# A change to a kernel

A Trainium2 kernel in raw Bass. Each change is traced through the code before it is run; then its result is given, and at the end why.

## The inputs

The reference program's inputs, by name, type and shape:

~~~text
r_item_emb_d128: float32 [2048, 128]
r_item_id: int32 [2048]
r_likes_level: int32 [2048]
r_views_level: int32 [2048]
r_item_seq: int32 [2048, 50]
L0_rec_item_table: float32 [91718, 128]
L0_rec_cate_table: float32 [11, 128]
L0_rec_mm_w: float32 [128, 128]
L0_rec_mm_b: float32 [128]
L0_rec_mm_ln_g: float32 [128]
L0_rec_mm_ln_b: float32 [128]
L0_rec_aw1: float32 [512, 64]
L0_rec_ab1: float32 [64]
L0_rec_aw2: float32 [64, 1]
L0_rec_ab2: float32 [1]
L0_rec_se_w1: float32 [5, 2]
L0_rec_se_b1: float32 [2]
L0_rec_se_w2: float32 [2, 5]
L0_rec_se_b2: float32 [5]
L0_rec_bil_W: float32 [4, 128, 128]
L0_rec_cross_K: float32 [2, 1920, 1920]
L0_rec_cross_bias: float32 [2, 1920]
L0_rec_w1: float32 [1920, 512]
L0_rec_b1: float32 [512]
L0_rec_ln1g: float32 [512]
L0_rec_ln1b: float32 [512]
L0_rec_w2: float32 [512, 256]
L0_rec_b2: float32 [256]
L0_rec_ln2g: float32 [256]
L0_rec_ln2b: float32 [256]
L0_rec_w3: float32 [256, 1]
L0_rec_b3: float32 [1]
~~~

## The kernel

This version passes the check below. Parts that the changes do not touch are left out, as marked.

~~~python
from contextlib import ExitStack
import concourse.bass as bass
from concourse import mybir
ALU = mybir.AluOpType
ACT = mybir.ActivationFunctionType
AX = mybir.AxisListType
F32 = mybir.dt.float32
F32R = mybir.dt.float32r
I32 = mybir.dt.int32
P = 128
EMB = 128
SEQ = 50
# ... lines 13 to 19 stand in the diff
NB = TPC * P
GRP = 10
SUB = 5
NG = SEQ // GRP
KG = 5
UNITS = FEATS // KG
# ... lines 26 to 32 stand in the diff
H2 = 256
RING = 4
WRING = 6
LOOK = RING - 1
FINAL = 9
SBUFS = 3
BANKS = 3
# ... lines 40 to 42 left out
DMA = 16
ROWS = {}
_at = 0
for _name, _n in (("mm_b", EMB), ("mm_g", EMB), ("mm_lb", EMB), ("ab1", HID), ("aw2", HID), ("b1", H1),
                  ("b2", H2), ("se_w1", 2 * FIELDS), ("se_b1", 2), ("se_w2", 2 * FIELDS), ("se_b2", FIELDS),
# ... lines 48 to 54 left out
for _name, _n in (("g1", 4), ("lb1", 4), ("g2", 2), ("lb2", 2), ("w3", 2 * TPC * TPC), ("cb", 2 * FEATS), ("ab1t", 1), ("aw2h", 2)):
# ... lines 56 to 58 left out
BLOCKS = 2 * FEATS * UNITS
STREAM = BLOCKS + FEATS
STEPS = 2 * FEATS
# ... lines 62 to 69 left out
        self.layer, self.n = (None, None) if chunk is None else divmod(k, FEATS)
# ... lines 71 to 75 left out
def make_plan():
# ... lines 77 to 84 left out
    for c in range(1, CHUNKS):
        at = open_steps + STEPS * (c - 1)
# ... lines 87 to 91 left out
        s, last = ks[0], ks[-1]
# ... lines 93 to 107 left out
def build(nc, idx_d, table_d, cate_d, embT_d, rows_d, cols_d, mmw_d, aw1_d, bil_d, kx_d, w1_d, w2_d, out_d, ntiles):
    assert sum(TILES) == ntiles
    with ExitStack() as ctx:
# ... lines 111 to 114 left out
        def sem(name):
            return ctx.enter_context(nc.semaphore(name))
        dnn_d = nc.dram_tensor("dnn_scratch", (ntiles, P, FEATS, P), F32, kind="Internal").ap()
        img_d = nc.dram_tensor("img_scratch", (ntiles, P, EMB), F32, kind="Internal").ap()
        xps = ps("xps", [P, BANKS + 1, 512])
        FCB = BANKS
        mps = xps[:, FCB, :]
# ... lines 122 to 128 left out
        tps2 = spare[:, 0:SUB * P]
# ... lines 130 to 132 left out
        x1f = sb("x1f", [P, TPC, FEATS, P])
        x0f = sb("x0f", [P, TPC, FEATS, P])
        assert nc.sbuf_base == x_at + 8 * TPC * FEATS * P
        X1l = nc.alloc_sbuf_tensor_at("X1l", [P, TPC, FEATS, P], F32R, offset=x_at)
        X0l = nc.alloc_sbuf_tensor_at("X0l", [P, TPC, FEATS, P], F32R, offset=x_at + 4 * TPC * FEATS * P)
        X0h = sb("X0h", [P, TPC, FEATS, P], F32R)
        X1h = sb("X1h", [P, TPC, FEATS, P], F32R)
        raw_at = -(-nc.sbuf_base // 32) * 32
        raw = sb("raw", [P, WRING, KG * P])
# ... lines 142 to 161 left out
        cb = tiny[:, 0:2]
# ... lines 163 to 181 left out
        dn = sb("dn", [P, TPC * H1 // P, P])
# ... lines 183 to 198 left out
        bil = sb("bil", [P, 4, EMB])
# ... lines 200 to 209 left out
        def col(name, k, n=1):
            a, _ = COLS[name]
            return cols[:, a + k:a + k + n]
# ... lines 213 to 229 left out
        raw_landed = [sem(f"raw_landed{i}") for i in range(WRING)]
        w_free = sem("w_free")
        x1_free = sem("x1_free")
        rows_landed = [sem(f"rows_landed{i}") for i in range(2)]
        split_free = sem("split_free")
        hi_done = sem("hi_done")
# ... lines 236 to 239 left out
        x_ready = sem("x_ready")
        x0_free = sem("x0_free")
        bank_free = sem("bank_free")
        mm_done = sem("mm_done")
# ... lines 244 to 250 stand in the diff
        S_free = sem("S_free")
        tp_ready = sem("tp_ready")
        tp_free = sem("tp_free")
# ... lines 254 to 264 left out
        scaled = sem("scaled")
# ... lines 266 to 279 left out
        dn_full = sem("dn_full")
# ... lines 281 to 291 left out
        TOTAL = CHUNKS * STREAM
# ... lines 293 to 296 left out
        ENDING = TOTAL - FINAL
# ... lines 298 to 302 left out
        def raw_slot(w):
            return w % WRING
# ... lines 305 to 308 left out
        def by_tile(x, c):
            return x.rearrange("p (t b) -> p t b", b=P)[:, 0:TILES[c], :]
# ... lines 311 to 321 left out
        def _(sp):
            sp.dma_start(idx_all[:, 0, :], idx_d[:, 0, :]).then_inc(idx_first, DMA)
            sp.dma_start(idx_all[:, 1:ntiles, :], idx_d[:, 1:ntiles, :]).then_inc(idx_in, DMA)
            sp.dma_start(dn[:].rearrange("p f b -> p (f b)"), embT_d).then_inc(img_in, DMA)
            sp.dma_start(mmw, mmw_d).then_inc(img_in, DMA)
            sp.dma_start(img_rows.rearrange("p q n -> p (q n)"), rows_d[:, 0:IMG_ROWS]).then_inc(img_in, DMA)
            sp.dma_start(rows[:], rows_d[:, IMG_ROWS:NROWS]).then_inc(consts_in, DMA)
            sp.dma_start(cols[:], cols_d).then_inc(consts_in, DMA)
            sp.dma_start(aw1, aw1_d.rearrange("(q p) n -> p q n", p=P)).then_inc(consts_in, DMA)
            sp.dma_start(bil[:], bil_d.rearrange("i d e -> d i e")).then_inc(late_in, DMA)
            sp.dma_start(w2[:], w2_d.rearrange("(k p) n -> p k n", p=P)).then_inc(late_in, DMA)
# ... lines 333 to 335 left out
            for w in range(ENDING):
                if w == TOTAL - STREAM + 2 * WRING:
                    sp.wait_ge(e_done, 1)
                    for f in range(ENDING, TOTAL):
                        sp.dma_start(final_slot(raw_final, f), source(f)).then_inc(final_landed, DMA)
                if w >= WRING:
                    sp.wait_ge(w_free, 1).then_inc(w_free, -1)
                src = source(w)
                sp.dma_start(raw[:, raw_slot(w), 0:width(w)], src).then_inc(raw_landed[raw_slot(w)], DMA)
            sp.wait_ge(out_stored, CHUNKS * DMA)
        @block.gpsimd
        def _(pool):
# ... lines 348 to 351 left out
            pool.wait_ge(idx_first, DMA)
            def gather(dst, table, t, s, landed):
# ... lines 354 to 356 left out
                ).then_inc(landed, DMA)
# ... lines 358 to 364 left out
            for t in range(ntiles):
                for g, (first, n) in enumerate(groups(t)):
                    if g == 2 and t + 1 < ntiles and t != LAST:
                        if t == 0:
                            pool.wait_ge(idx_in, DMA)
# ... lines 370 to 375 left out
                    for s in range(2 * n):
                        gather(e[:, first + s, :], table_d, t, first + s, there)
                        if t >= AHEAD and (s + 1) % SUB == 0:
                            pool.wait_ge(there, count - (GRP - s - 1) * DMA)
# ... lines 380 to 384 left out
        def _(pe):
            mm = nc.tensor.matmul
            def images():
                pe.wait_ge(img_in, 3 * DMA)
# ... lines 389 to 410 left out
            def hidden(shared=True, n=SUB):
                pe.wait_ge(te_ready, 1).then_inc(te_ready, -1)
                for a, b in ((0, 512), (512, SUB * P)) if n == SUB else ((0, n * P),):
                    if a and shared:
                        pe.wait_ge(hscore_free, 1).then_inc(hscore_free, -1)
                    for u in range(2):
                        last = mm(hsum[u * HID:(u + 1) * HID, a:b], A12[:], eT[:, u, a:b], start=True, stop=False)
                    if b == n * P:
                        last.then_inc(eT_free, 2)
                    for u in range(2):
                        last = mm(hsum[u * HID:(u + 1) * HID, a:b], A3[:], teT[:, u, a:b], start=False, stop=True)
                last.then_inc(h_ready, 1)
            def score(to=hscore, n=SUB):
                pe.wait_ge(hid_ready, 1).then_inc(hid_ready, -1)
                for s in range(n):
                    last = mm(to[:, 2 * s:2 * s + 2], hidT[:, s * P:(s + 1) * P], col("aw2h", 0, 2), start=True, stop=True)
                last.then_inc(score_ready, 1)
            def head_share(t):
# ... lines 429 to 431 left out
                mm(mps[:, P:2 * P], A02[:], tT[:, par, :], start=True, stop=True)
                mm(mps[:, 2 * P:2 * P + 1], tT[:, par, :], avec[:], start=True, stop=True).then_inc(m_ready, 1)
            def tail_turn2(t):
                pe.wait_ge(se_ready, 1).then_inc(se_ready, -1)
                pe.wait_ge(tp2_free, 1).then_inc(tp2_free, -1)
                for f in range(FIELDS):
                    last = nc.tensor.transpose(tps2[:, f * P:(f + 1) * P], S[:, t % SBUFS, f, :], ident[:])
                last.then_inc(tp2_ready, 1)
            def tail_turn(t):
                pe.wait_ge(se_ready, 1).then_inc(se_ready, -1)
                pe.wait_ge(tp_free, 1).then_inc(tp_free, -1)
# ... lines 443 to 455 stand in the diff
                if kg == 0:
                    pe.wait_ge(bank_free, 1).then_inc(bank_free, -1)
                w = c * STREAM + (layer * FEATS + n) * UNITS + kg
                low = raw_slot(w)
                pe.wait_ge(w_ready, 1).then_inc(w_ready, -1)
                for i in range(KG):
                    k = kg * KG + i
                    if n == 0:
                        pe.wait_ge(x_ready, 1).then_inc(x_ready, -1)
                    wh, wl = Wh[:, split_slot(w), i * P:(i + 1) * P], Wl[:, low, i * P:(i + 1) * P]
                    m0 = mm(out, wh, Xh[:, 0:T, k, :], start=(k == 0), stop=False)
                    m1 = mm(out, wh, Xl[:, 0:T, k, :], start=False, stop=False)
                    m2 = mm(out, wl, Xh[:, 0:T, k, :], start=False, stop=(k == FEATS - 1))
                    if i == 0:
                        m0.then_inc(split_free, 1)
                        if c and layer == 0 and n == 0 and kg == 0:
                            m1.then_inc(x0_free, 1)
                        if w:
                            m2.then_inc(w_free, 1)
                if kg == UNITS - 1:
                    m2.then_inc(mm_done, 1)
            def final_products(b):
                T = TILES[-1]
                for f in range(FINAL):
                    k = FEATS - FINAL + f
                    if b == 0:
                        pe.wait_ge(final_ready, 1).then_inc(final_ready, -1)
                        pe.wait_ge(x_ready, 1).then_inc(x_ready, -1)
                    w = ENDING + f
                    out, xh, xl = xps[:, b, :], X0h[:, b, k, :], X0l[:, b, k, :]
                    mm(out, xh, final_slot(hi_final, w), start=False, stop=False)
                    mm(out, xh, final_slot(lo_final, w), start=False, stop=False)
                    last = mm(out, xl, final_slot(hi_final, w), start=False, stop=(k == FEATS - 1))
                    if k == FEATS - 1:
                        last.then_inc(mm_done, 1)
                    if f == 0 and b > 1:
                        fc_w2(b - 2, b - 2)
# ... lines 493 to 498 stand in the diff
                whole = FEATS - FINAL if c == CHUNKS - 1 else FEATS
                for k, b in [(k, b) for k in range(whole) for b in tiles]:
                    if b == 0:
                        pe.wait_ge(w_ready, 1).then_inc(w_ready, -1)
                        pe.wait_ge(x_ready, 1).then_inc(x_ready, -1)
                    if k == 0 and b < BANKS:
                        pe.wait_ge(bank_free, 1).then_inc(bank_free, -1)
                    elif k == 0:
                        pe.wait_ge(bank4_free, 1).then_inc(bank4_free, -1)
                    w = c * STREAM + BLOCKS + k
                    s, low = split_slot(w), raw_slot(w)
                    out = xps[:, b, :]
                    xh, xl = X0h[:, b, k, :], X0l[:, b, k, :]
                    m0 = mm(out, xh, Wh[:, s, 0:H1], start=(k == 0), stop=False)
                    m1 = mm(out, xh, Wl[:, low, 0:H1], start=False, stop=False)
                    m2 = mm(out, xl, Wh[:, s, 0:H1], start=False, stop=(k == FEATS - 1))
                    if b == 0:
                        m0.then_inc(split_free, 1)
                        if c + 1 < CHUNKS and k:
                            m1.then_inc(x0_free, 1)
                    if b == 1:
                        m0.then_inc(w_free, 1)
                    if k == FEATS - 1 and b == 0:
                        m2.then_inc(mm_done, 1)
                if c + 1 < CHUNKS:
                    m2.then_inc(mm_done, 1)
                for b in range(T, BANKS):
                    pe.wait_ge(bank_free, 1).then_inc(bank_free, -1)
# ... lines 527 to 533 left out
            def fc_w2(j, bank=FCB):
# ... lines 535 to 537 left out
                for k in range(H1 // P):
                    last = mm(xps[:, bank, 0:H2], h1_T(j)[:, k, :], w2[:, k, :], start=(k == 0), stop=(k == H1 // P - 1))
                last.then_inc(fmm_ready, 1)
            def fc_turn2(js, bank=FCB):
# ... lines 542 to 544 left out
                for k in range(H2 // P):
                    for i, j in enumerate(js):
                        at = (len(js) * k + i) * P
                        last = nc.tensor.transpose(xps[:, bank, at:at + P], h2(j)[:, k * P:(k + 1) * P], ident[:])
                last.then_inc(fT_ready, 1)
            def fc_w3(T):
                pe.wait_ge(bank4_free, 1).then_inc(bank4_free, -1)
                for js in pairs(T):
                    pe.wait_ge(g_ready, 1).then_inc(g_ready, -1)
                    for j in js:
                        for k in range(H2 // P):
                            last = mm(mps[0:T, 0:P], col("w3", (k * TPC + j) * TPC, T), g2T([j], k)[:, 0, :],
                                      start=(j == 0 and k == 0), stop=(j == T - 1 and k == H2 // P - 1))
                last.then_inc(logits_ready, 1)
            def opening_step(p):
                if p.summed:
                    pe.wait_ge(hscore_free, 1).then_inc(hscore_free, -1)
                    score(hscore2, groups(p.summed[0])[p.summed[1]][1])
# ... lines 563 to 569 stand in the diff
                    transposes(*p.grp, 0)
                    transposes2(*p.grp, p.swing is not None)
                elif p.swing is not None:
                    head_turn()
                if p.share is not None:
                    head_share(p.share)
            def step(p):
                T, k = p.fc, p.k
                products(p.chunk, p.layer, p.n, 0)
                if T and 2 <= k < T + 2:
                    fc_turn1(k - 2)
# ... lines 581 to 587 stand in the diff
                if p.grp:
                    transposes(*p.grp, 1)
                elif p.swing is not None:
# ... lines 591 to 597 left out
                products(p.chunk, p.layer, p.n, 2)
                if T and 2 <= k < T + 2:
                    fc_w2(k - 2)
                if p.share is not None:
# ... lines 602 to 604 left out
                if p.lift is not None:
                    tail_turn(p.lift)
# ... lines 607 to 609 left out
            for p in opening:
                if p.lift == 0:
                    pe.wait_ge(late_in, 2 * DMA)
# ... lines 613 to 630 left out
        def _(act):
            af = nc.scalar.activation
            def done(ins):
                link(act, act_done, ins)
            def images():
                act.wait_ge(img_var, 1).then_inc(img_var, -1)
                af(img_sd, img_mv[:, :, 1], ACT.Sqrt, bias=eps[:]).then_inc(img_sd_ready, 1)
                act.wait_ge(img_norm, 1).then_inc(img_norm, -1)
                flat = dn[:].rearrange("p t n -> p (t n)")
                af(flat, flat, ACT.Gelu).then_inc(img_gelu, 1)
                act.wait_ge(img_gelu, 1).then_inc(img_gelu, -1)
                act.dma_start(img_d.rearrange("t p n -> p t n"), dn[:]).then_inc(img_stored, DMA)
                act.wait_ge(img_stored, DMA)
            def head_fetch(t):
                b = t % SBUFS
                act.dma_start(S[:, b, 3, :], img_d[t]).then_inc(img_landed[b], DMA)
# ... lines 647 to 652 left out
            def copy_eT2(swing, n):
                act.wait_ge(tp2_ready, 1).then_inc(tp2_ready, -1)
                act.wait_ge(eT_free, 1).then_inc(eT_free, -1)
                if swing is not None:
                    af(tT[:, swing % 2, :], gps2, ACT.Copy).then_inc(tT_ready, 1)
                done(af(eT[:, 1, 0:n * P], tps2[:, 0:n * P], ACT.Copy))
                act.sem_inc(tp2_free, 1)
                act.sem_inc(eT_ready, 1)
            def copy_tT(t):
                act.wait_ge(tp_ready, 1).then_inc(tp_ready, -1)
                done(af(tT[:, t % 2, :], gps, ACT.Copy))
                act.sem_inc(tp_free, 1)
                act.sem_inc(tT_ready, 1)
            def exps(t, g):
                first, n = groups(t)[g]
                act.wait_ge(sc_ready, 1).then_inc(sc_ready, -1)
                if g:
                    af(corr[:, g:g + 1], nmax[:, g - 1:g], ACT.Exp, scale=-1.0, bias=nmax[:, g:g + 1])
                done(af(pw[:, g % 2, 0:2 * n], sc[:, first:first + 2 * n], ACT.Exp, bias=nmax[:, g:g + 1], accum_out=gsum[:, g:g + 1]))
                act.sem_inc(p_ready, 1)
            def weigh(t, g):
                first, n = groups(t)[g]
                for s in range(2 * n):
                    x = e[:, first + s, :]
                    last = af(x, x, ACT.Copy, scale=pw[:, g % 2, s:s + 1])
                last.then_inc(weighed, 1)
            def tail_gate():
# ... lines 680 to 692 stand in the diff
                    done(af(dn[:, 0:FIELDS, :].rearrange("p s b -> p (s b)"), tps, ACT.Copy))
                    act.sem_inc(tp_free, 1)
                act.sem_inc(S_free, 1)
                act.sem_inc(seT_ready, 1)
# ... lines 697 to 712 stand in the diff
                if w == ENDING:
                    act.wait_ge(final_landed, FINAL * DMA)
                af(final_slot(hi_final, w), final_slot(raw_final, w), ACT.Copy).then_inc(hi_done, 1)
            def rows_load(c):
                act.wait_ge(x1_free, 1).then_inc(x1_free, -1)
                act.wait_ge(dnn_stored, DMA * (BASE[c] + TILES[c] - TILES[0]))
                for i, (a, b) in enumerate(LOADS):
                    act.dma_start(x1f[:, 0:TILES[c], a:b, :],
                                  dnn_d[BASE[c]:BASE[c] + TILES[c], :, a:b, :].rearrange("t p f b -> p t f b")).then_inc(rows_landed[i], DMA)
            def r_hi(c, k):
                for i, (a, _) in enumerate(LOADS):
                    if k == a:
                        act.wait_ge(rows_landed[i], c * DMA)
                act.wait_ge(x0_free, 1).then_inc(x0_free, -1)
                T = TILES[c]
                af(X0h[:, 0:T, k, :], x1f[:, 0:T, k, :], ACT.Copy).then_inc(hi_done, 1)
            def x_hi(c, layer, n):
                act.wait_ge(xnew_ready, 1).then_inc(xnew_ready, -1)
                Xh = X1h if layer == 0 else X0h
                af(Xh[:, 0:TILES[c], n, :], fresh(c, layer, n), ACT.Copy).then_inc(xhi_done, 1)
            def fc_sd(T):
                act.wait_ge(fvar_ready, 1).then_inc(fvar_ready, -1)
                af(fsd[:, 0:T], fmv[:, 0:T, 1], ACT.Sqrt, bias=eps[:]).then_inc(fsd_ready, 1)
            def fc_sd1(j):
                act.wait_ge(fvar_ready, 1).then_inc(fvar_ready, -1)
                af(fsd[:, j:j + 1], fmv[:, j, 1:2], ACT.Sqrt, bias=eps[:]).then_inc(fsd_ready, 1)
            def fc_gelu1(j, bank=FCB):
                act.wait_ge(fT_ready, 1).then_inc(fT_ready, -1)
                for k in range(H1 // P):
                    last = af(h1_T(j)[:, k, :], xps[:, bank, k * P:(k + 1) * P], ACT.Gelu, scale=col("g1", k), bias=col("lb1", k))
# ... lines 743 to 746 left out
            def fc_gelu2(js, bank=FCB):
                act.wait_ge(fT_ready, 1).then_inc(fT_ready, -1)
                n = len(js)
                for k in range(H2 // P):
                    last = af(g2T(js, k), xps[:, bank, n * k * P:n * (k + 1) * P].rearrange("p (t b) -> p t b", t=n),
                              ACT.Gelu, scale=col("g2", k), bias=col("lb2", k))
# ... lines 753 to 756 left out
            def fc_exp(c):
                T = TILES[c]
                act.wait_ge(logits_ready, 1).then_inc(logits_ready, -1)
                if c:
                    act.wait_ge(out_stored, c * DMA)
                done(af(probs[0:T, :], mps[0:T, 0:P], ACT.Exp, scale=-1.0, bias=neg_b3[0:T, :]))
                act.sem_inc(bank4_free, 1)
                act.sem_inc(lexp_ready, 1)
            def fc_out(c):
                act.wait_ge(probs_ready, 1).then_inc(probs_ready, -1)
                act.dma_start(out_d[BASE[c]:BASE[c] + TILES[c], :], probs[0:TILES[c], :]).then_inc(out_stored, DMA)
# ... lines 768 to 774 stand in the diff
                    head_fetch(p.fetch)
# ... lines 776 to 782 stand in the diff
                    copy_eT2(p.swing, n)
                elif p.swing is not None:
                    copy_tT(p.swing)
                if p.summed:
                    exps(*p.summed)
# ... lines 788 to 795 stand in the diff
                    r_hi(c, FEATS - 1)
                if T and k == T + 6:
# ... lines 798 to 800 left out
                if p.pair is not None:
                    tail_copy(p.pair)
                unit(c, 3 * k)
                if p.fetch is not None:
                    head_fetch(p.fetch)
# ... lines 806 to 812 stand in the diff
                if p.gate is not None:
                    tail_gate()
# ... lines 815 to 819 left out
                elif p.swing is not None:
# ... lines 821 to 826 left out
                if p.pair is not None:
                    tail_store(p.pair)
                if T and k in (1, T + 2):
                    fc_sd(T)
# ... lines 831 to 837 stand in the diff
                            final_hi(f)
                    else:
# ... lines 840 to 846 left out
            act.sem_inc(eT_free, 2)
            act.wait_ge(consts_ok, 1).then_inc(consts_ok, -1)
# ... lines 849 to 857 stand in the diff
                w1_stage(c)
            T = TILES[-1]
# ... lines 860 to 879 left out
        def _(dve):
            v = nc.vector
            def done(ins):
                link(dve, dve_done, ins)
            def images():
# ... lines 885 to 902 left out
                v.tensor_tensor(dn[:], dn[:], wide(2), ALU.add).then_inc(img_norm, 1)
            def head_aim(t):
                par, b = t % 2, t % SBUFS
                dve.wait_ge(img_landed[b], (t // SBUFS + 1) * DMA)
                dve.wait_ge(feat_landed[b], (t // SBUFS + 1) * (3 * DMA))
# ... lines 908 to 924 left out
            def times_target(t, n=SUB):
                par = t % 2
                dve.wait_ge(eT_ready, 2).then_inc(eT_ready, -2)
                if n == SUB:
                    v.tensor_tensor(teT[:].rearrange("p u (s b) -> p (u s) b", b=P), eT[:].rearrange("p u (s b) -> p (u s) b", b=P),
                                    tT[:, par:par + 1, :].to_broadcast([P, GRP, P]), ALU.mult).then_inc(te_ready, 1)
# ... lines 931 to 941 left out
            def softmax_max(t, g, scores=hscore):
# ... lines 943 to 952 left out
                v.tensor_scalar(nmax[:, g:g + 1], gmax[:], -1.0, before, ALU.mult, ALU.min).then_inc(sc_ready, 1)
# ... lines 954 to 962 left out
            def history(t, g):
# ... lines 964 to 968 left out
                done(v.tensor_reduce(hist[:] if g else acc[:, par, :], x, AX.X, ALU.add))
                dve.sem_inc(e_free, 1)
                if g:
                    done(v.scalar_tensor_tensor(out=acc[:, par, :], in0=acc[:, par, :], scalar=corr[:, g:g + 1],
                                                in1=hist[:], op0=ALU.mult, op1=ALU.add))
            def tail_fold(t):
                b = t % SBUFS
                done(v.tensor_scalar(S[:, b, 4, :], acc[:, t % 2, :], rinv[:], None, ALU.mult))
                done(v.tensor_reduce(z5[:, FIELDS - 1:FIELDS], S[:, b, FIELDS - 1, :], AX.X, ALU.add))
                last_w1 = row("se_w1").rearrange("p (j f) -> p j f", j=2)[:, :, FIELDS - 1]
                done(v.scalar_tensor_tensor(out=se2[:], in0=last_w1, scalar=z5[:, FIELDS - 1:FIELDS], in1=separt[:, t % 2, :],
                                            op0=ALU.mult, op1=ALU.add))
                w2v = row("se_w2").rearrange("p (f j) -> p f j", j=2)
                done(v.scalar_tensor_tensor(out=se10[:].rearrange("p (f j) -> p f j", j=2),
                                            in0=se2[:].rearrange("p (o j) -> p o j", o=1).to_broadcast([P, FIELDS, 2]),
                                            scalar=0.0, in1=w2v, op0=ALU.max, op1=ALU.mult))
                done(v.tensor_reduce(g5[:], se10[:].rearrange("p (f j) -> p f j", j=2), AX.X, ALU.add))
                done(v.tensor_tensor(g5[:], g5[:], row("se_b2"), ALU.add))
                dve.sem_inc(gate_ready, 1)
            def tail_gate_apply(t):
                b = t % SBUFS
                dve.wait_ge(gexp_ready, 1).then_inc(gexp_ready, -1)
                done(v.tensor_scalar(g5[:], g5[:], 1.0, None, ALU.add))
                done(v.reciprocal(g5[:], g5[:]))
# ... lines 993 to 1022 stand in the diff
                v.tensor_tensor(Wl[:, rs, 0:n], raw[:, rs, 0:n], Wh[:, slot, 0:n].bitcast(F32),
                                ALU.subtract).then_inc(lo_done, 1)
            def final_lo(w):
                dve.wait_ge(hi_done, 1).then_inc(hi_done, -1)
                v.tensor_tensor(final_slot(lo_final, w), final_slot(raw_final, w), final_slot(hi_final, w).bitcast(F32),
                                ALU.subtract).then_inc(final_ready, 1)
            def w_out():
                dve.wait_ge(lo_done, 1).then_inc(lo_done, -1)
                dve.sem_inc(w_ready, 1)
            def r_lo(c, k):
                T = TILES[c]
# ... lines 1034 to 1049 stand in the diff
                if layer == 1:
                    done(v.tensor_tensor(xn, xn, X1h[:, 0:T, n, :].bitcast(F32), ALU.add))
                    done(v.tensor_tensor(xn, xn, X1l[:, 0:T, n, :].bitcast(F32), ALU.add))
                dve.sem_inc(xnew_ready, 1)
# ... lines 1054 to 1068 stand in the diff
                done(v.bn_aggr(fmv[:, j, :], fstats[:]))
            def fc_rstd(T):
                dve.wait_ge(fsd_ready, 1).then_inc(fsd_ready, -1)
                done(v.reciprocal(frstd[:, 0:T], fsd[:, 0:T]))
            def fc_norm(j, x):
                return v.tensor_scalar(x, x, fmv[:, j, 0:1], frstd[:, j:j + 1], ALU.subtract, ALU.mult)
# ... lines 1075 to 1078 left out
            def fc_bias2(j, bank=FCB):
                dve.wait_ge(fmm_ready, 1).then_inc(fmm_ready, -1)
                done(v.tensor_tensor(h2(j), xps[:, bank, 0:H2], row("b2"), ALU.add))
# ... lines 1082 to 1089 left out
            def fc_probs(c):
                x = probs[0:TILES[c], :]
                dve.wait_ge(lexp_ready, 1).then_inc(lexp_ready, -1)
                done(v.tensor_scalar(x, x, 1.0, None, ALU.add))
                v.reciprocal(x, x).then_inc(probs_ready, 1)
            def h1_bias(b):
                done(v.tensor_tensor(h1[:, b, :], xps[:, b, :], row("b1"), ALU.add))
                dve.sem_inc(bank_free if b < BANKS else bank4_free, 1)
            def h1_rest(c):
                dve.wait_ge(mm_done, 1).then_inc(mm_done, -1)
                for b in range(1, TILES[c]):
                    h1_bias(b)
                if TILES[c] < BANKS:
                    dve.sem_inc(bank_free, BANKS - TILES[c])
            def opening_step(p):
                if p.neg is not None:
                    head_neg(p.neg)
                if p.summed:
                    softmax_max(*p.summed, hscore2)
                if p.open:
                    hidden_max(p.open[0], groups(p.open[0])[p.open[1]][1])
# ... lines 1111 to 1119 stand in the diff
                    tail_fold(p.fold)
                if p.gate is not None:
# ... lines 1122 to 1129 stand in the diff
                if c and k == 0:
                    r_lo(c, FEATS - 1)
                if prev:
# ... lines 1133 to 1143 left out
                if p.neg is not None:
# ... lines 1145 to 1155 left out
                        dve.sem_inc(e_done, 1)
                unit(c, 3 * k + 1)
                if prev:
# ... lines 1159 to 1165 stand in the diff
                unit_out(c, 3 * k + 2)
                if T and k == T + 6:
                    fc_probs(c - 1)
                if p.gate is not None:
                    tail_gate_apply(p.gate)
                if p.fold is not None:
                    tail_fold(p.fold)
                if p.aim is not None:
# ... lines 1174 to 1184 left out
            def w1_stage(c):
                for k in range(FEATS):
# ... lines 1187 to 1190 left out
                    if k == FEATS - 1 and c + 1 < CHUNKS:
                        dve.wait_ge(mm_done, 1).then_inc(mm_done, -1)
# ... lines 1193 to 1203 left out
            dve.sem_inc(bank_free, BANKS)
# ... lines 1205 to 1207 left out
            dve.wait_ge(consts_in, (NCONST - 1) * DMA)
            done(v.tensor_tensor(A02[:, 0:HID], aw1[:, 0, :], aw1[:, 2, :], ALU.add))
            done(v.tensor_copy(A02[:, HID:2 * HID], A02[:, 0:HID]))
            part = x1f[:, 0, 2, 0:HID]
            done(v.tensor_tensor(part, A02[:, 0:HID], row("aw2"), ALU.mult))
            done(v.tensor_reduce(avec[:], part, AX.X, ALU.add))
            done(v.tensor_tensor(part, row("ab1"), row("aw2"), ALU.mult))
            done(v.tensor_reduce(aconst[:], part, AX.X, ALU.add))
            done(v.tensor_tensor(aconst[:], aconst[:], row("ab2"), ALU.add))
            done(v.tensor_scalar(neg_b3, row("b3"), -1.0, None, ALU.mult))
            done(v.tensor_scalar(row("se_w1"), row("se_w1"), 1.0 / EMB, None, ALU.mult))
            done(v.tensor_copy(A3[:], aw1[:, 3, :]))
            done(v.tensor_tensor(A12[:], aw1[:, 1, :], aw1[:, 2, :], ALU.subtract))
            done(v.tensor_scalar(col("cb", 0, FEATS), col("cb", 0, FEATS), 1.0, None, ALU.add))
            dve.sem_inc(consts_ok, 2)
            dve.wait_ge(idx_first, DMA)
            dve.wait_ge(idx_in, DMA)
# ... lines 1225 to 1234 stand in the diff
                w1_stage(c)
            c, T = CHUNKS - 1, TILES[-1]
            def rstd(j):
                dve.wait_ge(fsd_ready, 1).then_inc(fsd_ready, -1)
                done(v.reciprocal(frstd[:, j:j + 1], fsd[:, j:j + 1]))
            def stats1(j):
                dve.wait_ge(mm_done, 1).then_inc(mm_done, -1)
# ... lines 1242 to 1266 left out
            if T < BANKS:
                dve.sem_inc(bank_free, BANKS - T)
# ... lines 1269 to 1312 left out
~~~

## The check

Each version is built for the chip and then run in the instruction-level simulator with its race detector on. The run must end, and the outputs must be finite and agree with the reference within bounds. A version can fail by a data race, a semaphore race, a deadlock, NaN or inf, wrong values, a read of memory that it has not written, or a refusal by the build. The simulator fills memory that was never written with NaN and refuses most reads of bytes that still belong to an earlier tile.

## Change 1, to the kernel above

~~~diff
--- before.py
+++ after.py
@@ -13,7 +13,7 @@
 HID = 64
 FIELDS = 5
 FEATS = FIELDS + FIELDS * (FIELDS - 1) // 2
-TILES = (4, 4, 4, 4)
+TILES = (2, 4, 4, 4, 2)
 CHUNKS = len(TILES)
 BASE = tuple(sum(TILES[:c]) for c in range(CHUNKS))
 TPC = max(TILES)
@@ -26,7 +26,7 @@
 EVEN = tuple((g * GRP, SUB) for g in range(NG))
 TAPER = EVEN[:NG - 1] + (((NG - 1) * GRP, 3), ((NG - 1) * GRP + 6, 2))
 LAST = TILES[0] - 1
-AHEAD = TILES[0] + 1
+AHEAD = TILES[0] + TILES[1]
 def groups(t):
     return TAPER if t == LAST else EVEN
 H1 = 512
@@ -244,7 +244,6 @@
         xnew_ready = sem("xnew_ready")
         xhi_done = sem("xhi_done")
         dnn_stored = sem("dnn_stored")
-        dn_free = sem("dn_free")
         feat_landed = [sem(f"feat_landed{i}") for i in range(SBUFS)]
         e_landed = [sem(f"e_landed{i}") for i in range(NG)]
         e_last = sem("e_last")
@@ -443,13 +442,53 @@
                 for f in range(FIELDS):
                     last = nc.tensor.transpose(tps[:, f * P:(f + 1) * P], S[:, t % SBUFS, f, :], ident[:])
                 last.then_inc(tp_ready, 1)
-            def tail_bilinear():
+            def tail_bilinear(t):
                 pe.wait_ge(seT_ready, 1).then_inc(seT_ready, -1)
                 pe.wait_ge(bank4_free, 1).then_inc(bank4_free, -1)
+                x = x0f[:, t] if t < TILES[0] else dn
                 for i in range(4):
-                    last = mm(mps[:, i * P:(i + 1) * P], bil[:, i, :], dn[:, i, :], start=True, stop=True)
+                    last = mm(mps[:, i * P:(i + 1) * P], bil[:, i, :], x[:, i, :], start=True, stop=True)
                 last.then_inc(m_ready, 1)
+            def first_products(layer, n, kg):
+                x, T = (x0f, x1f)[layer], TILES[0]
+                out = by_tile(xps[:, n % BANKS, :], 0)
+                if kg == 0:
+                    pe.wait_ge(bank_free, 1).then_inc(bank_free, -1)
+                w = (layer * FEATS + n) * UNITS + kg
+                rs = raw_slot(w)
+                pe.wait_ge(raw_landed[rs], DMA).then_inc(raw_landed[rs], -DMA)
+                for i in range(KG):
+                    k = kg * KG + i
+                    if n == 0:
+                        pe.wait_ge(x_ready, 1).then_inc(x_ready, -1)
+                    last = mm(out, raw[:, rs, i * P:(i + 1) * P], x[:, 0:T, k, :], start=(k == 0), stop=(k == FEATS - 1))
+                    if i == 0 and w:
+                        last.then_inc(w_free, 1)
+                if kg == UNITS - 1:
+                    last.then_inc(mm_done, 1)
+            def first_w1():
+                T = TILES[0]
+                assert 1 < T < BANKS
+                for k in range(FEATS):
+                    w = BLOCKS + k
+                    rs = raw_slot(w)
+                    pe.wait_ge(raw_landed[rs], DMA).then_inc(raw_landed[rs], -DMA)
+                    pe.wait_ge(x_ready, 1).then_inc(x_ready, -1)
+                    for b in range(T):
+                        if k == 0:
+                            pe.wait_ge(bank_free, 1).then_inc(bank_free, -1)
+                        last = mm(xps[:, b, :], x0f[:, b, k, :], raw[:, rs, 0:H1], start=(k == 0), stop=(k == FEATS - 1))
+                        if b == 0:
+                            last.then_inc(w_free, 1)
+                        if b == 1 and k < FEATS - 1:
+                            last.then_inc(x0_free, 1)
+                last.then_inc(mm_done, 2)
+                for b in range(T, BANKS):
+                    pe.wait_ge(bank_free, 1).then_inc(bank_free, -1)
             def products(c, layer, n, kg):
+                if c == 0:
+                    first_products(layer, n, kg)
+                    return
                 Xh, Xl = (X0h, X0l) if layer == 0 else (X1h, X1l)
                 T = TILES[c]
                 out = by_tile(xps[:, n % BANKS, :], c)
@@ -493,6 +532,9 @@
                     if f == 5 and b:
                         fc_turn1(b - 1, b - 1)
             def w1_products(c):
+                if c == 0:
+                    first_w1()
+                    return
                 T = TILES[c]
                 assert T > 1
                 tiles = [b for b in (0, 1, 3, 2) if b < T]
@@ -563,7 +605,7 @@
                 if p.open:
                     hidden(False, groups(p.open[0])[p.open[1]][1])
                 if p.pair is not None:
-                    tail_bilinear()
+                    tail_bilinear(p.pair)
                 if p.lift is not None:
                     tail_turn2(p.lift)
                 if p.grp:
@@ -581,7 +623,7 @@
                 if p.open:
                     hidden()
                 if p.pair is not None:
-                    tail_bilinear()
+                    tail_bilinear(p.pair)
                 if p.grp:
                     transposes(*p.grp, 0)
                 products(p.chunk, p.layer, p.n, 1)
@@ -680,13 +722,11 @@
                 act.wait_ge(gate_ready, 1).then_inc(gate_ready, -1)
                 af(g5[:], g5[:], ACT.Exp, scale=-1.0).then_inc(gexp_ready, 1)
             def tail_copy(t, opened=False):
-                if 0 < t <= TILES[0]:
-                    act.wait_ge(dn_free, 1).then_inc(dn_free, -1)
-                elif t:
+                if t > TILES[0]:
                     act.wait_ge(dnn_stored, DMA * (t - TILES[0]))
                 if opened:
                     act.wait_ge(tp2_ready, 1).then_inc(tp2_ready, -1)
-                    done(af(dn[:, 0:FIELDS, :].rearrange("p s b -> p (s b)"), tps2, ACT.Copy))
+                    done(af(x0f[:, t, 0:FIELDS, :].rearrange("p s b -> p (s b)"), tps2, ACT.Copy))
                     act.sem_inc(tp2_free, 1)
                 else:
                     act.wait_ge(tp_ready, 1).then_inc(tp_ready, -1)
@@ -697,16 +737,10 @@
             def tail_store(t):
                 act.wait_ge(dn_full, 1).then_inc(dn_full, -1)
                 act.dma_start(dnn_d[t], dn[:, 0:FEATS, :]).then_inc(dnn_stored, DMA)
-            def tail_hi(j):
-                act.wait_ge(dn_full, 1).then_inc(dn_full, -1)
-                a = FIELDS if j == LAST else 0
-                af(X0h[:, j, a:FEATS, :], dn[:, a:FEATS, :], ACT.Copy).then_inc(hi_done, 1)
-            def tail_hi_fields(j):
-                af(X0h[:, j, 0:FIELDS, :], dn[:, 0:FIELDS, :], ACT.Copy).then_inc(hi_done, 1)
             def w_hi(w):
                 rs, n = raw_slot(w), width(w)
                 act.wait_ge(raw_landed[rs], DMA).then_inc(raw_landed[rs], -DMA)
-                if w >= LOOK:
+                if w >= STREAM + LOOK:
                     act.wait_ge(split_free, 1).then_inc(split_free, -1)
                 af(Wh[:, split_slot(w), 0:n], raw[:, rs, 0:n], ACT.Copy).then_inc(hi_done, 1)
             def final_hi(w):
@@ -768,7 +802,7 @@
             def load_table(func):
                 done(af(warm, eps[:], func))
             def unit(c, b):
-                if c * STREAM + b + LOOK < ENDING:
+                if STREAM <= c * STREAM + b + LOOK < ENDING:
                     w_hi(c * STREAM + b + LOOK)
             def opening_step(p):
                 if p.fetch is not None:
@@ -776,7 +810,7 @@
                 if p.lift is not None:
                     tail_copy(p.lift, opened=True)
                     if p.lift == LAST:
-                        tail_hi_fields(p.lift)
+                        act.sem_inc(x_ready, FIELDS)
                 if p.grp:
                     n = groups(p.grp[0])[p.grp[1]][1]
                     copy_eT(0, n)
@@ -788,8 +822,6 @@
                     weigh(*p.summed)
                 if p.gate is not None:
                     tail_gate()
-                if p.pair is not None:
-                    tail_hi(p.pair)
             def step(p):
                 c, k, T = p.chunk, p.k, p.fc
                 if c and k == 0:
@@ -806,7 +838,7 @@
                 if p.summed:
                     exps(*p.summed)
                     weigh(*p.summed)
-                if p.n or p.layer:
+                if c and (p.n or p.layer):
                     x_hi(*((c, p.layer, p.n - 1) if p.n else (c, 0, FEATS - 1)))
                 if p.grp:
                     copy_eT(0)
@@ -831,7 +863,7 @@
             def w1_stage(c):
                 for k in range(FEATS):
                     unit(c, BLOCKS + k)
-                    if k == 0:
+                    if c and k == 0:
                         x_hi(c, 1, FEATS - 1)
                     if c == CHUNKS - 1:
                         for f in finals(k):
@@ -849,9 +881,6 @@
             images()
             for p in opening:
                 opening_step(p)
-                if p.k == 6:
-                    for w in range(LOOK):
-                        w_hi(w)
             for c in range(CHUNKS):
                 for p in chunks[c]:
                     step(p)
@@ -993,30 +1022,22 @@
                 done(v.tensor_tensor(S[:, b, :, :], S[:, b, :, :],
                                      g5[:].rearrange("p (f o) -> p f o", o=1).to_broadcast([P, FIELDS, EMB]), ALU.mult))
                 dve.sem_inc(se_ready, 1)
-            def tail_pairs():
+            def tail_pairs(t):
+                x = x0f[:, t] if t < TILES[0] else dn
                 dve.wait_ge(m_ready, 1).then_inc(m_ready, -1)
                 at = FIELDS
                 for i in range(4):
                     n = FIELDS - 1 - i
-                    v.tensor_tensor(dn[:, at:at + n, :], dn[:, i + 1:FIELDS, :],
+                    v.tensor_tensor(x[:, at:at + n, :], x[:, i + 1:FIELDS, :],
                                     mps[:, i * P:(i + 1) * P].rearrange("p (o b) -> p o b", o=1).to_broadcast([P, n, P]),
                                     ALU.mult).then_inc(dve_done, 1)
                     at += n
                 dve.wait_ge(dve_done, 4).then_inc(dve_done, -4)
                 dve.sem_inc(bank4_free, 1)
-                dve.sem_inc(dn_full, 1)
-            def tail_lo(j):
-                a = FIELDS if j == LAST else 0
-                dve.wait_ge(hi_done, 1).then_inc(hi_done, -1)
-                hi = X0h[:, j, a:FEATS, :].bitcast(F32)
-                done(v.tensor_tensor(X0l[:, j, a:FEATS, :], dn[:, a:FEATS, :], hi, ALU.subtract))
-                if j == LAST:
+                if t >= TILES[0]:
+                    dve.sem_inc(dn_full, 1)
+                elif t == LAST:
                     dve.sem_inc(x_ready, FEATS - FIELDS)
-                dve.sem_inc(dn_free, 1)
-            def tail_lo_fields(j):
-                dve.wait_ge(hi_done, 1).then_inc(hi_done, -1)
-                hi = X0h[:, j, 0:FIELDS, :].bitcast(F32)
-                v.tensor_tensor(X0l[:, j, 0:FIELDS, :], dn[:, 0:FIELDS, :], hi, ALU.subtract).then_inc(x_ready, FIELDS)
             def w_lo(w):
                 rs, slot, n = raw_slot(w), split_slot(w), width(w)
                 dve.wait_ge(hi_done, 1).then_inc(hi_done, -1)
@@ -1034,16 +1055,38 @@
                 dve.wait_ge(hi_done, 1).then_inc(hi_done, -1)
                 v.tensor_tensor(X0l[:, 0:T, k, :], x1f[:, 0:T, k, :], X0h[:, 0:T, k, :].bitcast(F32),
                                 ALU.subtract).then_inc(x_ready, 1)
+            def first_scale(layer, n):
+                T = TILES[0]
+                dve.wait_ge(mm_done, 1).then_inc(mm_done, -1)
+                v.scalar_tensor_tensor(out=(x1f, x0f)[layer][:, 0:T, n, :], in0=by_tile(xps[:, n % BANKS, :], 0),
+                                       scalar=col("cb", layer * FEATS + n), in1=x0f[:, 0:T, n, :], op0=ALU.add, op1=ALU.mult).then_inc(scaled, 1)
+            def first_end(layer, n):
+                T = TILES[0]
+                dve.wait_ge(scaled, 1).then_inc(scaled, -1)
+                dve.sem_inc(bank_free, 1)
+                if layer == 1:
+                    done(v.tensor_tensor(x0f[:, 0:T, n, :], x0f[:, 0:T, n, :], x1f[:, 0:T, n, :], ALU.add))
+                dve.sem_inc(x_ready, 1)
+                if layer == 1 and n == FEATS - 1:
+                    dve.sem_inc(x1_free, 1)
             def x_sum(c, layer, n):
+                if c == 0:
+                    return
                 T = TILES[c]
                 v.tensor_tensor(fresh(c, layer, n), X0h[:, 0:T, n, :].bitcast(F32), X0l[:, 0:T, n, :].bitcast(F32),
                                 ALU.add).then_inc(sum_done, 1)
             def x_scale(c, layer, n):
+                if c == 0:
+                    first_scale(layer, n)
+                    return
                 dve.wait_ge(sum_done, 1).then_inc(sum_done, -1)
                 dve.wait_ge(mm_done, 1).then_inc(mm_done, -1)
                 v.scalar_tensor_tensor(out=fresh(c, layer, n), in0=by_tile(xps[:, n % BANKS, :], c), scalar=col("cb", layer * FEATS + n),
                                        in1=fresh(c, layer, n), op0=ALU.add, op1=ALU.mult).then_inc(scaled, 1)
             def x_end(c, layer, n):
+                if c == 0:
+                    first_end(layer, n)
+                    return
                 T, xn = TILES[c], fresh(c, layer, n)
                 dve.wait_ge(scaled, 1).then_inc(scaled, -1)
                 dve.sem_inc(bank_free, 1)
@@ -1054,15 +1097,17 @@
                 if layer == 1 and n == FEATS - 1 and c + 1 < CHUNKS:
                     dve.sem_inc(x1_free, 1)
             def x_lo(c, layer, n):
+                if c == 0:
+                    return
                 T = TILES[c]
                 Xh, Xl = (X1h, X1l) if layer == 0 else (X0h, X0l)
                 dve.wait_ge(xhi_done, 1).then_inc(xhi_done, -1)
                 v.tensor_tensor(Xl[:, 0:T, n, :], fresh(c, layer, n), Xh[:, 0:T, n, :].bitcast(F32), ALU.subtract).then_inc(x_ready, 1)
             def unit(c, b):
-                if c * STREAM + b + LOOK < ENDING:
+                if STREAM <= c * STREAM + b + LOOK < ENDING:
                     w_lo(c * STREAM + b + LOOK)
             def unit_out(c, b):
-                if c * STREAM + b + LOOK < ENDING:
+                if STREAM <= c * STREAM + b + LOOK < ENDING:
                     w_out()
             def fc_stats(j, x):
                 done(v.bn_stats(fstats[:], x))
@@ -1111,9 +1156,7 @@
                 if p.grp:
                     times_target(p.grp[0], groups(p.grp[0])[p.grp[1]][1])
                 if p.pair is not None:
-                    if p.pair == LAST:
-                        tail_lo_fields(p.pair)
-                    tail_pairs()
+                    tail_pairs(p.pair)
                 for q in p.sums:
                     history(*q)
                 if p.fold is not None:
@@ -1122,8 +1165,6 @@
                     tail_gate_apply(p.gate)
                 if p.aim is not None:
                     head_aim(p.aim)
-                if p.pair is not None:
-                    tail_lo(p.pair)
             def step(p):
                 c, k, T = p.chunk, p.k, p.fc
                 prev = (c, p.layer, p.n - 1) if p.n else (c, 0, FEATS - 1) if p.layer else None
@@ -1159,7 +1200,7 @@
                     x_lo(*prev)
                 unit_out(c, 3 * k + 1)
                 if p.pair is not None:
-                    tail_pairs()
+                    tail_pairs(p.pair)
                 if p.grp:
                     times_target(p.grp[0])
                 unit(c, 3 * k + 2)
@@ -1225,10 +1266,6 @@
             images()
             for p in opening:
                 opening_step(p)
-                if p.k == 6:
-                    for w in range(LOOK):
-                        w_lo(w)
-                        w_out()
             for c in range(CHUNKS):
                 for p in chunks[c]:
                     step(p)
~~~

### Trace

1. Hunks in order.
- `TILES` becomes (2,4,4,4,2): sum 16, CHUNKS 5, BASE 0,2,6,10,14, TPC still 4. LAST becomes 1 and AHEAD 6.
- `dn_free` goes.
- PE: `tail_bilinear(t)` picks x0f or dn. `first_products` and `first_w1` are new and use raw, x0f, x1f, `raw_landed`, `x_ready`, `w_free`, `x0_free`, `bank_free`, `mm_done`.
- ACT: `tail_copy` writes x0f when opened. `tail_hi*` go, the split_free threshold moves, `unit` starts at STREAM, ACT increments `x_ready`, `x_hi` is gated by c, and the warm-up loop goes.
- DVE: `tail_pairs(t)`, `first_scale`, `first_end`; early returns for c==0; `tail_lo*` and the warm-up go.

2. Aliases. X1l is placed at `x_at` and X0l at `x_at + 4*TPC*FEATS*P`, and the assert on `sbuf_base` makes them overlay x1f and x0f. Plane (b,k) of x0f is therefore the same bytes as plane (b,k) of X0l. The new chunk-0 working storage is the later low-part storage, so every reuse needs an edge.

3. Raw ring. With KG=5, UNITS is 3, BLOCKS 90 and STREAM 105. SP waits for one `w_free` from w=6 on. `first_products` increments at the first matmul of every w>0, and `first_w1` at b==0 of every w. MATMULs complete in program order by the Trainium skill's TensorE page, so the increment at w says w-1 has been read. DMA 6 (slot 0) follows w=1's first matmul. A middle one, DMA 56 (slot 2), needs 51 increments, so w=51 has begun and w=50 is read. Chunk 0 gives 104 increments, and w=105 continues with `if w: m2.then_inc(w_free, 1)`. The counts join without a gap.

4. `raw_landed` changes consumer from PE to ACT at w=105. Could ACT's `w_hi(105)` take the increment of w=99, also slot 3? ACT reaches it in `w1_stage(0)` at k=12 (102+LOOK 3). DMA 105 itself waits for 100 increments of `w_free`, after PE's decrement for 99. On ACT's side, `r_hi` waits for `x0_free`. Fourteen planes must be handled in that stage, because `r_hi(c, FEATS - 1)` stands in the next step 0; by k=12 at least plane 10 (w=100) would be done. The exact line inside the loop is left out, but the gate is consistent with the counts.

5. Split ring. w=105, 106 and 107 use Wh slots that chunk 0 never touched; 108 is the first to wait, and `split_free` increments start at w=105. This is the old rule shifted by STREAM. `w_ready` shifts too: chunk 0's PE no longer waits on it, and `unit_out` starts at 105. Units 102, 103 and 104 supply three, replacing the warm-up.

6. `x0_free`. `first_w1` increments at b==1 for k=0..13, 14 in all. `products(1,0,0,0)` adds the fifteenth under `if c and layer == 0 and n == 0 and kg == 0`. With T=2, b==1 is plane k's last reader, so `r_hi(1,k)`, then `hi_done`, then `r_lo` writing X0l plane k all follow it. The fifteenth is in PE order after plane 14. No overwrite of a plane still being read arises.

7. x1f. `rows_load(1)` DMAs over x1f after `x1_free`, raised once in `first_end(1,14)`. That follows mm_done of the last layer-1 product and the completed add that reads x1f, so both engines have finished. It also wants dnn_stored 4*16: tiles 2 to 5, matching stores only for t>=2.

8. Banks. Layers take one and return one. `first_w1` takes two at k==0 and one at the end; `h1_bias` returns two, `h1_rest` one. 3=3. bank4 is not taken for T=2, and `h1_bias(3)` does not run. `mm_done` +2 meets the two DVE waits, `if k == FEATS - 1` and `h1_rest`. No matmul carries two increments: the k=14, b=1 one skips `x0_free`.

9. Arithmetic. Layer 0: x1 = (Wx0+cb)*x0, with cb already holding +1. Layer 1: x0f becomes (Wx1+cb)*x0, then adds x1f. In-place x0f is safe because PE reads only x1f in layer 1. `first_end` waits for `scaled` before the add. Operands: PSUM plus SBUF with a pointer scalar on VectorE, and F32 by F32 matmuls of 256 moving columns. All are legal.

10. Removed waits in `tail_copy`. Tiles 0 and 1 go to their own x0f[:, t], so no reuse wait is needed. Tile 2 is the first in dn after the images; ACT itself waited for `img_stored`. Tile 3 waits for one store, issued after `dn_full`, which follows both PE's and DVE's reads of tile 2. x0f's earlier contents, if any, lie in left-out lines; ACT does wait for `consts_ok` before the opening.

11. `xnew_ready`, `xhi_done` and `sum_done` are skipped on both sides for c==0 (`if c and (p.n or p.layer)`, the early returns). `hi_done` loses both its opening producers and its consumers. Balanced.

12. `x_ready` now has two incrementing engines: ACT `act.sem_inc(x_ready, FIELDS)` and DVE +10. Are they ordered? ACT raises `seT_ready` inside `tail_copy`, before the +5. PE's bilinear waits only for `seT_ready`, then `m_ready` releases DVE to its +10. Along that chain alone, +5 is not before +10, and PE's first `x_ready >= 1` could be met by either.
Data: the fields were complete (`done`) before `seT_ready`, which PE has already taken, so reading them early is harmless. Planes 5 to 14 are at risk only if +5 could stand in for a pair. The k=0..4 waits consume five; the k=5 wait needs a sixth, which only DVE's +10 can supply. All 15 are consumed before `first_end` adds more.

13. Correction to the breadth of that concern: it may be ordered anyway. If any group or swing lies between lift and pair, ACT's later `eT_ready` or `tT_ready` reaches DVE first. The plan lines are left out, so this cannot be closed. Whether the detector objects to two unordered increments of which every mix gives the same result, the Trainium skill does not say.

14. Last chunk, T=2. `w1_products` uses tiles [0,1] and drains `range(T, BANKS)`; DVE has `if T < BANKS`. `final_products` with b=1 calls `fc_turn1(0,0)`. The rest of the ending is left out; the printed parts are written in T.

15. Weighing. Rings, banks, aliases and arithmetic close. The riskiest new access is r_lo's write to X0l over x0f while PE still runs W1, closed by `if b == 1 and k < FEATS - 1: last.then_inc(x0_free, 1)`. The open point is the two-engine `x_ready`, a possible semaphore race without a data consequence. A pass is the likelier forecast, with a semaphore race second.

Verdict before the run: it passes the check (chance of passing: 62 in 100).

### Result

The version failed with a semaphore race.

~~~text
SemaphoreRace: DVE (I-19014) increments semaphore 135:x_ready from 0 to 10 and is not ordered after PE (I-4230)'s wait for it >= 1, which can be met by Activation (I-14570) (incremented it to 5) and also by this update: on hardware the wait may pass after either.
~~~

## Trying a fix

Step 12 found it: PE's `x_ready` wait (I-4230) was met by Activation's +5 (I-14570), while DVE's 0-to-10 update (I-19014) hangs only on `seT_ready`, raised earlier. Activation's +5 must precede `seT_ready`; raising it inside `tail_copy` keeps the fields' early release.

~~~diff
--- before.py
+++ after.py
@@ -728,4 +728,6 @@
                     act.wait_ge(tp2_ready, 1).then_inc(tp2_ready, -1)
                     done(af(x0f[:, t, 0:FIELDS, :].rearrange("p s b -> p (s b)"), tps2, ACT.Copy))
+                    if t == LAST:
+                        act.sem_inc(x_ready, FIELDS)
                     act.sem_inc(tp2_free, 1)
                 else:
@@ -810,6 +812,4 @@
                 if p.lift is not None:
                     tail_copy(p.lift, opened=True)
-                    if p.lift == LAST:
-                        act.sem_inc(x_ready, FIELDS)
                 if p.grp:
                     n = groups(p.grp[0])[p.grp[1]][1]
~~~

The +5 now precedes `seT_ready`, so `tail_bilinear`, `m_ready` and DVE's +10 all follow it; an increment ordered after the counted one is safe. The total stays 15, and the copy is complete before the +5. No wait is added and the +5 only moves earlier on the same engine, so no new deadlock arises. The remaining risk is a later fault in chunk 0's handover or the two-tile ending, which rests partly on left-out lines. Chance of passing: 77 in 100.

The patched version passed the check.

The pass confirms that the check takes +5, `seT_ready`, the bilinear matmuls, `m_ready`, +10 as a chain; no chip ran it. The patch cures the fault by adding the missing order. The fields' planes still go out ahead of the pairs. The try's "hangs only on `seT_ready`" leaves out `pe.wait_ge(bank4_free, 1)` in `tail_bilinear`; by the message, that wait did not order the +10 after the +5 either. That the copy is complete before the +5 rests on `link`, whose lines are left out.

## Why change 1 failed

The rule is the checker's: an increment that a wait did not count, but that could also meet that wait, must be ordered after that wait or after the increments it counted. Before the change both opening increments of `x_ready` were DVE's, in `tail_lo_fields` and then `tail_lo`, and DVE's own waits on `dve_done` between them supplied that. On the printed code only the checker objected: whichever update met a wait, the data were right. No chip run was made.

The trace in hindsight. Step 12 found the exact pair, `act.sem_inc(x_ready, FIELDS)` against DVE's +10, and said the first wait "could be met by either". Its "waits only for `seT_ready`" passes over the `bank4_free` wait in the same function, which by the message did not supply the order. Its argument that the data are safe holds, but it answers a different question from the check's, which lists "a semaphore race" as a failure with no exemption for harmless mixes.

Step 13 hoped that a group or swing between lift and pair would order ACT before DVE. Such an edge would have been enough, and the patched version passes by supplying one; the first run shows that the plan did not. The other safe order was also missing: PE runs the bilinear first and waits for `x_ready` later.

Step 15 then ranked a found race below a pass. The removed `tail_lo_fields` and `tail_lo` showed that one engine had made both increments. The counts in steps 3, 6 and 8 stand on recount.

To carry over. When a change adds an increment of a semaphore or moves one to another engine, check whether any wait can be met by either of two updates, with the update it did not count ordered neither after that wait nor after the updates it counted; this checker reports that even when every interleaving leaves the data right.
